# A change to a kernel

A Trainium2 kernel in raw Bass. Each change is traced through the code before it is run; then its result is given, and at the end why.

## The inputs

From the reference program:

~~~python
kernel_name = 'mk_vit_tower_cls_d1_tok_img768_r4_a2165b'
~~~

The reference program's inputs, by name, type and shape:

~~~text
x: float32 [64, 3, 224, 224]
cls_tok: float32 [1, 1, 192]
L0_tok_z: float32 [768, 192]
L0_tok_pos_enc: float32 [196, 192]
L0_attn_w_qkv: float32 [576, 192]
L0_attn_w_g0: float32 [288, 96]
L0_attn_w_g1: float32 [288, 96]
L0_attn_w_proj: float32 [192, 192]
L0_attn_b_proj: float32 [192]
L0_ffn_Wg: float32 [128, 192]
L0_ffn_e_bias: float32 [128]
L0_ffn_W_gate_up: float32 [128, 192, 928]
L0_ffn_W_down: float32 [128, 464, 192]
L0_ffn_Wsg: float32 [192, 928]
L0_ffn_Wsu: float32 [192, 928]
L0_ffn_Wsd: float32 [928, 192]
~~~

## The kernel

This version passes the check below. Parts that the changes do not touch are left out, as marked.

~~~python
import concourse.bass as bass
from concourse import mybir
from contextlib import ExitStack
IMAGES, CHANNELS, SIDE, PATCH = 64, 3, 224, 16
GRID = SIDE // PATCH
PATCHES = GRID * GRID
TOKENS = PATCHES + 1
DIM = 192
HALF = DIM // 2
HEADS, HEAD_DIM, HEAD_PAD = 8, 24, 32
SCALE = float(HEAD_DIM) ** -0.5
ROWS = 99
PADDED = 2 * ROWS
FEATURES = CHANNELS * PATCH * PATCH
FCHUNKS = FEATURES // 128
TILE_IMAGES = 8
TILES = IMAGES // TILE_IMAGES
TROWS = TILE_IMAGES * GRID
EXPERTS, TOP, CAP, EHID = 128, 6, 192, 464
ECHUNK, ECHUNKS = 116, 4
SHID, SCHUNKS = 928, 8
ROUTE_SCALE = 2.5
FIRST, REST = 128, 64
SPLIT = 16.0
# ... lines 25 to 31 stand in the diff
UNITS = HEADS + 2
G0, G1 = 0, 5
UNIT_HEAD = {n: h for h, n in enumerate(n for n in range(UNITS) if n not in (G0, G1))}
FF_SLOT = 3
SUM_PARTS, SUM_STEPS = 128, 8
SUM_COLS = NTOK * DIM // SUM_PARTS // SUM_STEPS
# ... lines 38 to 44 left out
class Steps:
    def __init__(self, engine, sem, base=0):
        self.engine, self.sem, self.base, self.n = engine, sem, base, 0
    def link(self, ins, carrier=None):
        self.wait(self.mark(ins))
        if carrier is not None:
            self.engine.sem_inc(carrier, 1)
# ... lines 52 to 57 left out
def need(engine, sem, value):
    if isinstance(value, int) and value <= 0:
        return
    engine.wait_ge(sem, value)
def embed(nc, PS, t, x, cls_tok, z, pos_enc, w_qkv, w_g0, w_g1, w_proj, b_proj, Wg, e_bias,
          Wsg, Wsu, Wsd, hseq, xdisp, out):
# ... lines 64 to 66 left out
    def sem(name):
        return ctx.enter_context(nc.semaphore(name))
    ximg = sb("ximg", [TROWS, 2, CHANNELS, PATCH * SIDE])
    prow = sb("prow", [TROWS, 2, FEATURES])
    patchT = sb("patchT", [128, 2, FCHUNKS, TROWS])
    zw = sb("zw", [128, FCHUNKS, DIM])
    vbuf = sb("vbuf", [TROWS, 2, GRID, DIM])
    hbuf = sb("hbuf", [TROWS, GRID, DIM])
    pos = sb("pos", [TROWS, GRID, DIM])
    prods = sb("prods", [TROWS, 2, 2, 2, DIM])
    y2 = sb("y2", [TROWS, GRID])
    sums = sb("sums", [TROWS, 2, 2, GRID])
    norm = sb("norm", [TROWS, GRID])
    th = sb("th", [TROWS, GRID])
    s = sb("s", [TROWS, GRID])
    x2 = sb("x2", [TROWS, GRID])
    xy = sb("xy", [TROWS, GRID])
    num = sb("num", [TROWS, GRID])
    den = sb("den", [TROWS, GRID])
    alpha = sb("alpha", [TROWS, GRID])
    beta = sb("beta", [TROWS, GRID])
# ... lines 88 to 93 stand in the diff
    n_gate = sb("n_gate", [EXPERTS, DIM])
    ws1 = sb("ws1", [FIRST, 2, SHID])
    ws2 = sb("ws2", [REST, 2, SHID])
    s_loaded = sem("s_loaded")
    s_high, s_low = sem("s_high"), sem("s_low")
    zero_set = sem("zero_set")
# ... lines 100 to 105 stand in the diff
    w_turned = sem("w_turned")
    w_copied = sem("w_copied")
    x_loaded = [sem(f"x_loaded{p}") for p in range(2)]
    rows_sb = sem("rows_sb")
# ... lines 110 to 112 left out
    right_sb = sem("right_sb")
    v_ps = sem("v_ps")
    v_sb = sem("v_sb")
    v_prod = sem("v_prod")
# ... lines 117 to 122 stand in the diff
    pchain = sem("a_pchain")
    carrier = sem("a_carrier")
    pos_ready = sem("pos_ready")
    xsrc = x.rearrange("b c (g p) w -> b g c (p w)", p=PATCH)
    hdst = hseq.rearrange("(i b r g) d -> i r b (g d)", g=GRID, r=GRID, b=TILE_IMAGES)
    UNIT = GRID
    turn = []
    def spread(ap):
        return ap.rearrange("p h d -> p (h d)")
    for k in range(6):
        src = [spread(n_qkv[:, k, c]) for c in range(2)]
        if k < 4:
            w = t["wq"] if k < 2 else t["wk"]
            dst = [w[:, c, k % 2, :, 0:HEAD_DIM] for c in range(2)]
        else:
            dst = [t["wv"][:, c, (k - 4) * HALF:(k - 3) * HALF] for c in range(2)]
        turn.append((src, dst, SCALE if k < 2 else 1.0, HALF))
    for g in range(2):
        for part in range(3):
            turn.append(([spread(n_g[:, g, part])], [t["wg"][:, g, part, :]], SCALE if part == 0 else 1.0, HALF))
    for k in range(2):
# ... lines 144 to 150 stand in the diff
            def load(tile, par):
                images = xsrc[bass.ds(tile * TILE_IMAGES, TILE_IMAGES)]
                for c in range(CHANNELS):
                    sp.dma_start(ximg[:, par, c, :], images[:, :, c, :].rearrange("b g f -> g b f")
                                 ).then_inc(x_loaded[par], 16)
            load(0, 0)
            sp.dma_start(zw[:], z.rearrange("(k p) d -> p k d", p=128)).then_inc(z_loaded, 16)
# ... lines 158 to 177 stand in the diff
                sp.dma_start(ws1[:, kind], w[0:FIRST]).then_inc(s_loaded, 16)
                sp.dma_start(ws2[:, kind], w[FIRST:DIM]).then_inc(s_loaded, 16)
            sp.dma_start(t["wsd"][:], Wsd.rearrange("(j p) d -> p j d", p=ECHUNK)).then_inc(w_kept, 16)
            sp.dma_start(t["bproj"][:], b_proj.rearrange("(a d) -> a d", a=1).broadcast_to([ROWS, DIM])
                         ).then_inc(w_kept, 16)
            sp.dma_start(t["ebias"][:], e_bias.rearrange("(a d) -> a d", a=1).broadcast_to([ROWS, EXPERTS])
# ... lines 184 to 204 stand in the diff
            for w in (n_qkv, n_g, n_p):
                nc.gpsimd.memset(w[:], 0.0).then_inc(spread_set, 1)
            nc.gpsimd.memset(t["ident"][:], 0.0).then_inc(zero_set, 1)
# ... lines 208 to 211 left out
            nc.gpsimd.memset(empty[:], 0.0).then_inc(zero_set, 1)
# ... lines 213 to 217 left out
            nc.gpsimd.affine_select(out=t["ident"][:], in_=t["ident"][:], compare_op=ALU.not_equal, fill=1.0,
                                    base=0, pattern=[[-1, 128]], channel_multiplier=1).then_inc(ident_set, 1)
            nc.gpsimd.affine_select(out=t["tri"][:], in_=t["tri"][:], compare_op=ALU.is_gt, fill=0.0,
                                    base=0, pattern=[[1, ROWS]], channel_multiplier=-1)
            nc.gpsimd.iota(t["sinks"][:], [[HALF, 2]], base=0, channel_multiplier=1,
                           allow_small_or_imprecise_dtypes=True)
            nc.gpsimd.iota(t["rbase"][:], [[-CAP, EXPERTS]], base=int(SLOT_TOP), channel_multiplier=0,
                           allow_small_or_imprecise_dtypes=True)
            chain.link(nc.gpsimd.iota(t["tid"][:], [[ROWS, 2]], base=-SINK, channel_multiplier=1,
                                      allow_small_or_imprecise_dtypes=True))
            pool.wait_ge(v_dot, 1)
            chain.link(nc.gpsimd.tensor_tensor(norm[:], y2[:], halfp[:], ALU.pow))
            nc.gpsimd.tensor_scalar(norm[:], norm[:], 1e-15, None, ALU.max).then_inc(tanh_in, 1)
            pool.wait_ge(tanh_in, 1)
            chain.link(nc.gpsimd.tensor_tensor(x2[:], norm[:], minus1[:], ALU.pow))
            pool.wait_ge(tanh_out, 1)
            chain.link(nc.gpsimd.tensor_tensor(s[:], th[:], x2[:], ALU.mult))
            for w in range(GRID):
                last = nc.gpsimd.tensor_scalar(pos[:, w], pos[:, w], s[:, w:w + 1], None, ALU.mult)
            last.then_inc(pos_ready, 1)
            first = chain.n
            def tile(tl, par, base):
                step = Steps(pool, pchain, base)
                link = step.link
                a, v = sums[:, par, 0], sums[:, par, 1]
                pool.wait_ge(v_dot, 2 + UNIT // 2 * (tl + 1))
                link(nc.gpsimd.tensor_tensor(norm[:], a, halfp[:], ALU.pow), carrier)
                nc.gpsimd.tensor_scalar(norm[:], norm[:], 1e-15, None, ALU.max).then_inc(tanh_in, 1)
                pool.wait_ge(tanh_in, tl + 2)
                link(nc.gpsimd.tensor_tensor(s[:], norm[:], minus1[:], ALU.pow))
                pool.wait_ge(tanh_out, tl + 2)
                link(nc.gpsimd.tensor_tensor(s[:], th[:], s[:], ALU.mult))
                link(nc.gpsimd.tensor_tensor(x2[:], s[:], s[:], ALU.mult))
                link(nc.gpsimd.tensor_tensor(x2[:], x2[:], a, ALU.mult))
                link(nc.gpsimd.tensor_tensor(xy[:], s[:], v, ALU.mult), carrier)
                link(nc.gpsimd.tensor_scalar(xy[:], xy[:], 2.0, 1.0, ALU.mult, ALU.add))
                link(nc.gpsimd.tensor_tensor(num[:], xy[:], y2[:], ALU.add))
                link(nc.gpsimd.tensor_tensor(den[:], x2[:], y2[:], ALU.mult))
                link(nc.gpsimd.tensor_tensor(den[:], den[:], xy[:], ALU.add), carrier)
                link(nc.gpsimd.tensor_scalar(den[:], den[:], 1e-15, None, ALU.max))
                link(nc.gpsimd.tensor_tensor(den[:], den[:], minus1[:], ALU.pow))
# ... lines 259 to 270 stand in the diff
                                    hbuf[:].rearrange("p g d -> p (g d)")).then_inc(h_stored, 16)
                return step.n
            per = tile(0, 0, first)
            assert tile(1, 1, first + per) == per
            with pool.Fori(1, TILES // 2) as k:
                for par in range(2):
                    assert tile(2 * k + par, par, first + per * (2 * k + par)) == per
            pool.wait_ge(h_stored, 16 * TILES)
# ... lines 279 to 286 stand in the diff
                                               t["ident"][0:k, 0:k])
                last.then_inc(w_turned, 1)
            pe.wait_ge(z_loaded, 16)
            def turns(u, par):
                if isinstance(u, int):
                    need(pe, left_sb, u - 1)
                    need(pe, right_sb, u - 1)
# ... lines 294 to 296 left out
                pe.wait_ge(rows_sb, u + 1)
                w = wloc
                for k in range(FCHUNKS):
                    src = prow[:, w % 2, k * 128:(k + 1) * 128]
                    ins = nc.tensor.transpose(PS[:, 2 * (w % 2) + k // 3, (k % 3) * 128:(k % 3) * 128 + TROWS],
                                              src, t["ident"][0:TROWS, 0:TROWS])
# ... lines 303 to 335 stand in the diff
            nc.scalar.activation(th[:], norm[:], ACT.Tanh).then_inc(tanh_out, 1)
            def pair(tl, par, m):
                act.wait_ge(v_ps, UNIT * tl + 2 * m + 2)
                if m == 0:
                    need(act, h_sb, tl - 1)
                nc.scalar.activation(
                    vbuf[:, par, 2 * m:2 * m + 2].rearrange("p w d -> p (w d)"),
                    PS[0:TROWS, 4 + (par * (UNIT // 2) + m) % 2, 0:2 * DIM], ACT.Copy).then_inc(v_sb, 1)
            def rows(tl, par, w):
                need(act, right_ps, UNIT * tl + w - 1)
                nc.scalar.activation(
                    prow[:, w % 2].rearrange("r (f q) -> r f q", q=PATCH),
                    ximg[:, par].rearrange("r c (p w q) -> r (c p) w q", p=PATCH, w=GRID)[:, :, w, :],
                    ACT.Copy).then_inc(rows_sb, 1)
# ... lines 350 to 355 stand in the diff
                    if w + 1 < GRID:
                        rows(tl, par, w + 1)
                    elif tl + 1 < TILES:
                        first_rows(tl + 1)
                    act.wait_ge(left_ps, UNIT * tl + w + 1)
                    nc.scalar.activation(
                        patchT[:, w % 2, 0:3, :],
                        PS[:, 2 * (w % 2), 0:384].rearrange("p (k r) -> p k r", k=3)[:, :, 0:TROWS],
# ... lines 364 to 382 stand in the diff
                    if len(dst.shape) == 3:
                        src = src.rearrange("p (h d) -> p h d", d=HEAD_DIM)
                    last = nc.vector.tensor_scalar(dst, src, scale, None, ALU.mult)
                last.then_inc(w_copied, 1)
            dve.wait_ge(pos_loaded, 16)
            for turn_of in range(2):
                if turn_of:
                    dve.wait_ge(pos_ready, 1)
                nc.vector.tensor_tensor(hbuf[:], pos[:], pos[:], ALU.mult).then_inc(v_prod, 1)
                dve.wait_ge(v_prod, turn_of + 1)
                nc.vector.tensor_reduce(y2[:], hbuf[:], AX.X, ALU.add).then_inc(v_dot, 1)
            def dots(tl, par, m):
                dve.wait_ge(v_sb, UNIT // 2 * tl + m + 1)
                v = vbuf[:, par, 2 * m:2 * m + 2]
                nc.vector.tensor_tensor(prods[:, m % 2, 0], v, v, ALU.mult)
                nc.vector.tensor_tensor(prods[:, m % 2, 1], v, pos[:, 2 * m:2 * m + 2], ALU.mult).then_inc(v_prod, 1)
# ... lines 399 to 428 stand in the diff
    def sb(name, shape, dt=fp32):
        return ctx.enter_context(nc.sbuf_tensor(name, shape, dt))
    def sem(name):
        return ctx.enter_context(nc.semaphore(name))
    zeros = sb("zeros", [SUM_PARTS, SUM_COLS])
# ... lines 434 to 444 left out
    gqk = sb("gqk", [HALF, 2, PADDED])
# ... lines 446 to 466 left out
    tanh = sb("tanh", [ECHUNK, 2, PADDED])
# ... lines 468 to 482 left out
    best = sb("best", [ROWS, 2, 8])
    slot = sb("slot", [ROWS, 2, 2, 8], u32)
    taken = sb("taken", [ROWS, EXPERTS])
# ... lines 486 to 492 stand in the diff
    xt_ps, xt_ready = sem("xt_ps"), sem("xt_ready")
    q_ps, q_ready = sem("q_ps"), sem("q_ready")
    k_ps, k_ready = sem("k_ps"), sem("k_ready")
# ... lines 496 to 520 left out
    c_norm, c_att, c_ffn, c_slot, c_row = (sem(f"c_{n}") for n in ("norm", "att", "ffn", "slot", "row"))
# ... lines 522 to 524 left out
    def tiles(bank, rows, width, used=None):
        return PS[0:rows, bank, 0:2 * width].rearrange("p (t k) -> p t k", t=2)[:, :, 0:used or width]
    def both(ap):
        return ap.unsqueeze(1).broadcast_to([ap.shape[0], 2, ap.shape[1]])
    def steps(engine, step):
        step(0, 0, 0, True, False, down=False)
        step(1, 0, 1, True, True, down=False)
        for s in range(2, 4):
            step(s, s // 2, s % 2, True, True)
        with engine.Fori(2, IMAGES // 2 - 1) as k:
            for par in range(2):
                step(2 * k + par, k, par, True, True)
        step(IMAGES - 2, IMAGES // 2 - 1, 0, True, True)
        step(IMAGES - 1, IMAGES // 2 - 1, 1, True, True, last=True)
        step(IMAGES, IMAGES // 2, 0, False, True)
        step(IMAGES + 1, IMAGES // 2, 1, False, False)
    with nc.Block() as block:
        @block.sync
        def _(sp):
# ... lines 544 to 546 left out
            def load(image, p):
                src = image * PATCHES
                sp.dma_start(hin[1:ROWS, p, 0, :], hseq[bass.ds(src, ROWS - 1), :]).then_inc(h_loaded[p], 16)
                sp.dma_start(hin[0:ROWS - 1, p, 1, :], hseq[bass.ds(src + ROWS - 1, ROWS - 1), :]
                             ).then_inc(h_loaded[p], 16)
            def store(f, p):
                sp.wait_ge(out_ready, f + 1)
                sp.dma_start(out[bass.ds(f * TOKENS, ROWS), :], obuf[:, p, 0, :]).then_inc(stored[p], 16)
                sp.dma_start(out[bass.ds(f * TOKENS + ROWS, ROWS - 1), :], obuf[0:ROWS - 1, p, 1, :]
# ... lines 556 to 569 stand in the diff
            sp.wait_ge(zeroed, 16)
            for p in range(2):
                sp.wait_ge(stored[p], 32 * (IMAGES // 2))
        @block.gpsimd
        def _(pool):
            nc.gpsimd.memset(hin[:], 0.0).then_inc(ready, 1)
            nc.gpsimd.memset(zeros[:], 0.0).then_inc(ready, 1)
# ... lines 577 to 581 left out
            def norm1(a, half, p):
                pool.wait_ge(ve1_ready, a + 1)
                nc.gpsimd.tensor_tensor(rstd1[:], ve1[:], t["mhalf"][:], ALU.pow).then_inc(rstd1_ready, 1)
                pool.wait_ge(h_loaded[p], 32 * (half + 1))
# ... lines 586 to 591 stand in the diff
                    rows = ROWS - tile
                    for k in range(TOP):
                        nc.gpsimd.indirect_dma_start(
                            xdisp[:, :], bass.IndirectOffsetOnAxis(slot[0:rows, p, tile, k:k + 1], 0),
# ... lines 596 to 598 left out
            def step(s, half, par, att, ffn, last=False, down=True):
# ... lines 600 to 602 left out
                if att and not last:
# ... lines 604 to 606 left out
            steps(pool, step)
# ... lines 608 to 611 left out
        def _(pe):
            mm, turn, ident = nc.tensor.matmul, nc.tensor.transpose, t["ident"]
            def product(dst, pairs):
                for n, (l, r) in enumerate(pairs):
                    ins = mm(dst, l, r, start=(n == 0), stop=(n == len(pairs) - 1))
                return ins
            def cols(src, tile):
                return src[:, tile * ROWS:(tile + 1) * ROWS]
            def turn_rows(bank, src, width):
                for c in range(2):
                    for tile in range(2):
                        ins = turn(PS[0:width, bank, c * PADDED + tile * ROWS:c * PADDED + (tile + 1) * ROWS],
                                   src[:, tile, c * width:(c + 1) * width], ident[0:ROWS, 0:ROWS])
                return ins
            def group_qk(bank, g, src):
                for part in range(2):
                    ins = product(PS[0:HALF, bank, part * PADDED:(part + 1) * PADDED],
                                  [(t["wg"][:, g, part, :], src)])
                ins.then_inc(gqk_ps, 1)
            def group_v(bank, g, src):
                for tile in range(2):
                    ins = product(PS[0:ROWS, bank, tile * HALF:(tile + 1) * HALF],
                                  [(cols(src, tile), t["wg"][:, g, 2, :])])
                ins.then_inc(gv_ps, 1)
            def scores(s, n):
                if n >= 2:
                    pe.wait_ge(p_ready, UNITS * s + n - 1)
                elif n == 1:
# ... lines 640 to 648 left out
                for tile in range(2):
                    ins = mm(PS[0:ROWS, n % 2, tile * PADDED:(tile + 1) * PADDED], cols(q, tile), k,
                             start=True, stop=True)
                ins.then_inc(s_ps, 1)
            def turn_probs(s, n):
# ... lines 654 to 656 left out
                for kt in range(2):
                    for tile in range(2):
                        ins = turn(PS[0:ROWS, 2 + n % 2, kt * PADDED + tile * ROWS:kt * PADDED + (tile + 1) * ROWS],
                                   cols(prob[:, n % 2, tile, :], kt), ident[0:ROWS, 0:ROWS])
                ins.then_inc(t_ps, 1)
            def values(s, n):
                pe.wait_ge(t_ready, UNITS * s + n + 1)
                if n in (G0, G1):
                    g = int(n == G1)
                    pe.wait_ge(gv_ready, 2 * s + 1 + g)
                    product(PS[:, 7, 0:PADDED], [(gv[:, kt].rearrange("p h d -> p (h d)"), probT[:, n % 2, kt, :]) for kt in range(2)]
# ... lines 668 to 670 left out
                if h == 0:
                    need(pe, h2_ready, s)
                at, blk = (h % 4) * HEAD_PAD, h // 4
                ins = product(PS[at:at + HEAD_PAD, 4, blk * PADDED:(blk + 1) * PADDED],
# ... lines 675 to 677 left out
            def ffn_chunk(s, j):
                if j >= 2:
                    pe.wait_ge(inter_ready, SCHUNKS * (s - 1) + j - 1)
                elif j == 1:
# ... lines 682 to 684 left out
                for kind in range(2):
                    ins = product(PS[0:ECHUNK, 5 + j % 2, kind * PADDED:(kind + 1) * PADDED],
# ... lines 687 to 690 left out
            def down_part(s, first, end):
                if first == 0:
                    pe.wait_ge(inter_ready, SCHUNKS * (s - 1))
                for m in range(first, end):
                    tile, j = m // SCHUNKS, m % SCHUNKS
                    ins = mm(PS[0:ROWS, 6, tile * DIM:(tile + 1) * DIM], cols(inter[:, j, :], tile), t["wsd"][:, j, :],
# ... lines 697 to 699 left out
            def turn_tokens(a):
                pe.wait_ge(xn_ready, a + 1)
                need(pe, hx_ready, 2 * a)
                turn_rows(7, xn[:].rearrange("p t c h d -> p t (c h d)"), 128).then_inc(xt_ps, 1)
            turn_tokens(0)
            def step(s, half, par, att, ffn, last=False, down=True):
                if down:
                    down_part(s, 0, DOWN_PARTS[0])
                if att:
                    pe.wait_ge(xt_ready, s + 1)
                    need(pe, p_ready, UNITS * s)
                    for blk in range(2):
                        ins = product(PS[:, 0, blk * PADDED:(blk + 1) * PADDED],
                                      [(t["wq"][:, c, blk].rearrange("p h d -> p (h d)"), xT[:, c, :]) for c in range(2)])
                    ins.then_inc(q_ps, 1)
                if att:
                    need(pe, t_ready, UNITS * s)
                    group_qk(3, 0, xT[:, 0, :])
                    for blk in range(2):
                        ins = product(PS[:, 1, blk * PADDED:(blk + 1) * PADDED],
                                      [(t["wk"][:, c, blk].rearrange("p h d -> p (h d)"), xT[:, c, :]) for c in range(2)])
                    ins.then_inc(k_ps, 1)
                if ffn:
                    pe.wait_ge(yt_ready, s)
                    for tile in range(2):
                        ins = product(PS[0:ROWS, 4, tile * DIM:(tile + 1) * DIM],
                                      [(cols(yT[:, c, :], tile), t["wp"][:, c, :]) for c in range(2)])
                    ins.then_inc(proj_ps, 1)
                if att:
                    for tile in range(2):
                        ins = product(PS[0:ROWS, 2, tile * DIM:(tile + 1) * DIM],
                                      [(cols(xT[:, c, :], tile), t["wv"][:, c, :]) for c in range(2)])
# ... lines 732 to 735 left out
                for n in range(UNITS + 2):
# ... lines 737 to 741 left out
                    if ffn:
                        if n == 1:
                            pe.wait_ge(xn2_ready, s)
                            need(pe, count_used, s - 1)
                            for at, width, col in ((0, FIRST, 0), (FIRST, REST, PADDED)):
                                for tile in range(2):
                                    ins = turn(PS[0:width, 5, col + tile * ROWS:col + (tile + 1) * ROWS],
                                               xrow[:, 1 - par, tile, at:at + width], ident[0:ROWS, 0:ROWS])
                            ins.then_inc(x2t_ps, 1)
                        if n == FF_SLOT:
                            pe.wait_ge(x2t_ready, s)
                            need(pe, out_ready, s - 1)
                            for tile in range(2):
                                ins = product(PS[0:ROWS, 6, tile * EXPERTS:(tile + 1) * EXPERTS],
                                              [(cols(x1, tile), t["wgate1"][:]), (cols(x2, tile), t["wgate2"][:])])
# ... lines 757 to 770 left out
                    if ffn and n == UNITS + 1:
# ... lines 772 to 774 left out
                        first, second = mask[:, 0, :], mask[0:ROWS - 1, 1, :]
                        product(PS[0:ROWS, 5, 0:EXPERTS], [(tri[:], first)])
                        product(PS[0:ROWS, 5, EXPERTS:2 * EXPERTS], [(ones[:], first), (tri[0:ROWS - 1, :], second)])
                        product(PS[0:ROWS, 5, 2 * EXPERTS:3 * EXPERTS],
                                [(ones[:], first), (ones[0:ROWS - 1, :], second)]).then_inc(count_ps, 1)
                    if att and n == UNITS + 1:
                        if not last:
                            turn_tokens(s + 1)
                        values(s, UNITS - 1)
            steps(pe, step)
        @block.scalar
        def _(act):
            act.wait_ge(ready, READY)
            def copy(dst, src):
                return nc.scalar.activation(dst, src, ACT.Copy)
            def group_values():
                return copy(gv[:, :, :, 0:HEAD_DIM],
                            tiles(7, ROWS, HALF).rearrange("p t (h d) -> p t h d", d=HEAD_DIM))
# ... lines 793 to 796 left out
            def step(s, half, par, att, ffn, last=False, down=True):
                if att:
# ... lines 799 to 804 left out
                    copy(vn[:, :, :, 0:HEAD_DIM], tiles(2, ROWS, DIM).rearrange("p t (h d) -> p t h d", d=HEAD_DIM)
# ... lines 806 to 808 left out
                for n in range(UNITS + 2):
# ... lines 810 to 816 left out
                    if ffn and n == FF_SLOT:
                        act.wait_ge(logit_ps, s)
                        nc.scalar.activation(elog[:], tiles(6, ROWS, EXPERTS), ACT.Exp, scale=-1.0
                                             ).then_inc(elog_ready, 1)
                    if ffn and FF_SLOT <= n < FF_SLOT + SCHUNKS:
                        j = n - FF_SLOT
                        act.wait_ge(ff_ps, SCHUNKS * (s - 1) + j + 1)
                        nc.scalar.activation(tanh[:, j % 2, :], PS[0:ECHUNK, 5 + j % 2, 0:PADDED], ACT.Tanh,
                                             scale=0.5 / SPLIT).then_inc(tanh_ready, 1)
# ... lines 826 to 836 left out
                if att and not last:
                    turned_tokens(s + 1)
            steps(act, step)
        @block.vector
        def _(dve):
            V = nc.vector
# ... lines 843 to 846 left out
            def stats(chain, src, st, mv, ve, done):
                for tile in range(2):
                    last = V.bn_stats(st[:, tile], src[:, tile])
                chain.link(last, carrier)
                for tile in range(2):
                    last = V.bn_aggr(mv[:, tile], st[:, tile])
                chain.link(last)
                V.tensor_scalar(ve[:], mv[:, :, 1], 1e-5, None, ALU.add).then_inc(done, 1)
# ... lines 855 to 859 left out
            def norm1_apply(a, p, chain):
                dve.wait_ge(rstd1_ready, a + 1)
                need(dve, xt_ps, a)
                for tile in range(2):
                    last = V.tensor_scalar(xn[:, tile].rearrange("p c h d -> p (c h) d")[:, :, 0:HEAD_DIM],
                                           hin[:, p, tile].rearrange("p (h d) -> p h d", d=HEAD_DIM), mv1[:, tile, 0:1], rstd1[:, tile:tile + 1],
                                           ALU.subtract, ALU.mult)
                last.then_inc(xn_ready, 1)
                assert chain.n == N_NORM
            def normalise_and_gate(s, n, j):
# ... lines 870 to 872 left out
                if j is not None:
                    bank = 5 + j % 2
# ... lines 875 to 883 left out
                if j is not None:
                    ffn_chain.wait(gated_ready)
                    V.tensor_tensor(inter[:, j, :], gated[:, j % 2, :], u, ALU.mult).then_inc(inter_ready, 1)
# ... lines 887 to 908 left out
            def weigh(f):
                link = row_chain.link
# ... lines 911 to 923 left out
            def place_tokens(s):
                link = ffn_chain.link
# ... lines 926 to 929 left out
            def choose_slots(f, p, piece):
# ... lines 931 to 943 left out
                if piece == 3:
                    V.tensor_scalar(slot[:, p], best[:], -1.0, SLOT_TOP, ALU.mult, ALU.add).then_inc(slot_ready, 1)
            ffn_chain = chain_att = row_chain = parf = None
            def step(s, half, par, att, ffn, last=False, down=True):
# ... lines 948 to 953 left out
                if att:
                    dve.wait_ge(gqk_ps, 2 * s + 1)
                    V.tensor_copy(gqk[:], tiles(3, HALF, PADDED)).then_inc(gqk_ready, 1)
# ... lines 957 to 960 left out
                if ffn:
                    dve.wait_ge(proj_ps, s)
                    dve.wait_ge(hb_ready, s)
                    V.tensor_tensor(h2[:, parf], tiles(4, ROWS, DIM), hb[:, parf], ALU.add).then_inc(h2_ready, 1)
                    dve.wait_ge(h2_ready, s)
                    stats(ffn_chain, h2[:, parf], stats2, mv2, ve2, ve2_ready)
                for n in range(UNITS + 2):
# ... lines 968 to 971 left out
                    if att and n == 4:
                        dve.wait_ge(gqk_ps, 2 * s + 2)
                        V.tensor_copy(gqk[:], tiles(7, HALF, PADDED)).then_inc(gqk_ready, 1)
# ... lines 975 to 1002 left out
                    if att and n == 3:
                        dve.wait_ge(hx_ps, 2 * s + 1)
                        V.tensor_copy(hxT[:, 0], PS[:, 7, 0:PADDED])
                        V.tensor_tensor(cur[:], xT[:, 1], PS[:, 7, 0:PADDED], ALU.add).then_inc(hx_ready, 1)
# ... lines 1007 to 1021 left out
                if att:
                    dve.wait_ge(heads_ps, s + 1)
                    V.tensor_tensor(yT[:], tiles(4, 128, PADDED), hxT[:], ALU.add).then_inc(yt_ready, 1)
# ... lines 1025 to 1031 left out
def experts(nc, PS, t, Wgu, Wd, xdisp, out, out2):
# ... lines 1033 to 1035 left out
    def sem(name):
        return ctx.enter_context(nc.semaphore(name))
# ... lines 1038 to 1083 left out
    def pair(w, p, m):
        return w[:, p, :, 2 * m * ECHUNK:2 * (m + 1) * ECHUNK]
    with nc.Block() as block:
        @block.sync
        def _(sp):
# ... lines 1089 to 1105 left out
            def step(e, q, b):
# ... lines 1107 to 1117 left out
        def _(pe):
            mm, turn, ident = nc.tensor.matmul, nc.tensor.transpose, t["ident"]
            def product(dst, pairs):
                for n, (l, r) in enumerate(pairs):
                    ins = mm(dst, l, r, start=(n == 0), stop=(n == len(pairs) - 1))
                return ins
# ... lines 1124 to 1157 left out
            def step(e, q, b):
# ... lines 1159 to 1167 left out
        def _(act):
            def copy(dst, src, scale=1.0):
                return nc.scalar.activation(dst, src, ACT.Copy, scale=scale)
            def high_up(q, b, m):
# ... lines 1172 to 1175 left out
                copy(pair(w2hl[0:REST], p, m), pair(w2, d, m), SPLIT).then_inc(high_w[m], 1)
            def high_rows(e, p):
# ... lines 1178 to 1180 left out
                copy(x2lh[REST:2 * REST, p], PS[0:REST, BX, CAP:2 * CAP]).then_inc(high_x, 1)
            def silu(e, m):
                act.wait_ge(up_ps, 2 * e + m + 1)
                nc.scalar.activation(act_g[:, m], PS[0:ECHUNK, BG + m, 0:2 * CAP].rearrange("p (j s) -> p j s", j=2),
                                     ACT.Silu, scale=1.0 / SPLIT).then_inc(silu_sb, 1)
            high_rows(0, 0)
            high_up(0, 0, 0)
            def step(e, q, b):
# ... lines 1189 to 1199 left out
        def _(dve):
            V = nc.vector
            def low_up(e, b, m):
# ... lines 1203 to 1205 left out
                V.scalar_tensor_tensor(pair(w2hl[REST:2 * REST], p, m), pair(w2, d, m), SPLIT,
                                       pair(w2hl[0:REST], p, m), ALU.mult, ALU.subtract).then_inc(low_w[m], 1)
# ... lines 1208 to 1212 left out
            def gate(e, p, m):
# ... lines 1214 to 1216 left out
                V.tensor_tensor(inter[:, p, 2 * m:2 * m + 2], act_g[:, m], PS[0:ECHUNK, BU + m, 0:2 * CAP].rearrange(
                    "p (j s) -> p j s", j=2), ALU.mult).then_inc(gate_sb, 1)
# ... lines 1219 to 1231 left out
            def step(e, q, b):
# ... lines 1233 to 1246 left out
        def _(pool):
            def add(e, q, b):
# ... lines 1249 to 1257 left out
            def merge():
# ... lines 1259 to 1261 left out
                wide = [ap.rearrange("n d -> (n d)").rearrange("(r f) -> r f", f=2048) for ap in (out[0:NTOK], out2)]
                nc.gpsimd.dma_start(wide[0], wide[1], max_dma_last_dim=8192, accum_op=ALU.add).then_inc(merged, 16)
                pool.wait_ge(merged, 16)
            def step(e, q, b):
# ... lines 1266 to 1271 left out
def program(nc, x, cls_tok, z, pos_enc, w_qkv, w_g0, w_g1, w_proj, b_proj, Wg, e_bias, Wgu, Wd, Wsg, Wsu, Wsd, out):
    with ExitStack() as ctx:
        hseq = nc.dram_tensor("hseq", [IMAGES * PATCHES, DIM], fp32, kind="Internal").ap()
        xdisp = nc.dram_tensor("xdisp", [SLOTS, XCOLS], fp32, kind="Internal").ap()
        out2 = nc.dram_tensor("out2", [NTOK, DIM], fp32, kind="Internal").ap()
# ... lines 1277 to 1313 left out
~~~

## The check

Each version is built for the chip and then run in the instruction-level simulator with its race detector on. The run must end, and the outputs must be finite and agree with the reference within bounds. A version can fail by a data race, a semaphore race, a deadlock, NaN or inf, wrong values, a read of memory that it has not written, or a refusal by the build. The simulator fills memory that was never written with NaN and refuses most reads of bytes that still belong to an earlier tile.

## Change 1, to the kernel above

~~~diff
--- before.py
+++ after.py
@@ -25,7 +25,8 @@
 SLOTS = EXPERTS * CAP
 XCOLS = DIM + EXPERTS + 1
 NTOK = IMAGES * TOKENS
-FILL_PARTS, FILL_CHUNKS, FILL_STEPS = 128, 96, 8
+FILL_PARTS, FILL_CHUNKS, FILL_STEPS, FILL_FIRST = 128, 96, 8, 5
+FILL_EACH = FILL_CHUNKS // FILL_STEPS
 FILL_COLS = SLOTS * XCOLS // FILL_PARTS // FILL_CHUNKS
 SINK = NTOK
 SLOT_TOP = 32768.0
@@ -88,6 +89,9 @@
     halfp = sb("halfp", [TROWS, GRID])
     minus1 = sb("minus1", [TROWS, GRID])
     empty = sb("empty", [FILL_PARTS, FILL_COLS])
+    r_qkv = vbuf[0:HALF, 1, 0:6]
+    r_g = vbuf[0:HALF, 1, 6:9].rearrange("p k d -> p (k d)").rearrange("p (g k d) -> p g k d", g=2, k=3)
+    r_p = vbuf[0:HALF, 1, 9:11]
     n_qkv = sb("n_qkv", [HALF, 6, 2, 4, HEAD_PAD])
     n_g = sb("n_g", [HALF, 2, 3, 4, HEAD_PAD])
     n_p = sb("n_p", [HALF, 2, 2, 4, HEAD_PAD])
@@ -100,6 +104,7 @@
     spread_set = sem("spread_set")
     ident_set = sem("ident_set")
     w_loaded = sem("w_loaded")
+    w_spread = sem("w_spread")
     z_loaded = sem("z_loaded")
     w_kept = sem("w_kept")
     pos_loaded = sem("pos_loaded")
@@ -117,6 +122,8 @@
     v_dot = sem("v_dot")
     tanh_in = sem("tanh_in")
     tanh_out = sem("tanh_out")
+    ab_ready = sem("ab_ready")
+    pb_sb = sem("pb_sb")
     h_sb = sem("h_sb")
     h_stored = sem("h_stored")
     filled = sem("filled")
@@ -144,7 +151,8 @@
         turn.append(([spread(n_p[:, k, c]) for c in range(2)],
                      [t["wp"][:, c, k * HALF:(k + 1) * HALF] for c in range(2)], 1.0, HALF))
     turn.append(([n_gate[:, 0:FIRST], n_gate[:, FIRST:DIM]], [t["wgate1"][:], t["wgate2"][0:REST]], 1.0, EXPERTS))
-    W_LOADS, W_KEPT = 15, 3
+    W_LOADS, W_KEPT = 5, 3
+    JOIN = {10: range(0, 3), 11: range(3, 7), 12: range(7, 11), 13: range(11, GRID)}
     with nc.Block() as block:
         @block.sync
         def _(sp):
@@ -158,20 +166,10 @@
             sp.dma_start(pos[:].rearrange("p w d -> p (w d)"),
                          pos_enc.rearrange("(g w) d -> g (w d)", w=GRID).unsqueeze(1).broadcast_to(
                              [GRID, TILE_IMAGES, GRID * DIM])).then_inc(pos_loaded, 16)
-            sp.wait_ge(spread_set, 3)
-            for k in range(6):
-                sp.dma_start(n_qkv[:, k].rearrange("p c h d -> p (c h) d")[:, :, 0:HEAD_DIM],
-                             w_qkv[k * HALF:(k + 1) * HALF].rearrange("p (h d) -> p h d", d=HEAD_DIM)
-                             ).then_inc(w_loaded, 16)
+            sp.dma_start(r_qkv, w_qkv.rearrange("(k p) d -> p k d", p=HALF)).then_inc(w_loaded, 16)
             for g, w in enumerate((w_g0, w_g1)):
-                for k in range(3):
-                    sp.dma_start(n_g[:, g, k, :, 0:HEAD_DIM],
-                                 w[k * HALF:(k + 1) * HALF].rearrange("p (h d) -> p h d", d=HEAD_DIM)
-                                 ).then_inc(w_loaded, 16)
-            for k in range(2):
-                sp.dma_start(n_p[:, k].rearrange("p c h d -> p (c h) d")[:, :, 0:HEAD_DIM],
-                             w_proj[k * HALF:(k + 1) * HALF].rearrange("p (h d) -> p h d", d=HEAD_DIM)
-                             ).then_inc(w_loaded, 16)
+                sp.dma_start(r_g[:, g], w.rearrange("(k p) d -> p k d", p=HALF)).then_inc(w_loaded, 16)
+            sp.dma_start(r_p, w_proj.rearrange("(k p) d -> p k d", p=HALF)).then_inc(w_loaded, 16)
             sp.dma_start(n_gate[:], Wg).then_inc(w_loaded, 16)
             load(1, 1)
             for kind, w in enumerate((Wsg, Wsu)):
@@ -184,21 +182,14 @@
                          ).then_inc(w_kept, 16)
             sp.wait_ge(zero_set, 10)
             slots = xdisp.rearrange("(p n) c -> p (n c)", p=FILL_PARTS).rearrange("p (k f) -> p k f", k=FILL_CHUNKS)
-            each = FILL_CHUNKS // FILL_STEPS
-            def fill(step):
-                sp.dma_start(slots[:, step * each:(step + 1) * each],
-                             empty[:].unsqueeze(1).broadcast_to([FILL_PARTS, each, FILL_COLS])).then_inc(filled, 16)
-            fill(0)
-            sp.dma_start(out[SINK:SINK + CAP].rearrange("(t p) d -> p t d", t=2),
-                         empty[0:HALF, 0:2 * DIM].rearrange("p (t d) -> p t d", t=2)).then_inc(filled, 16)
-            for k in range(TILES // 2 - 1):
-                for par in range(2):
-                    sp.wait_ge(rows_sb, UNIT * (2 * k + par + 1))
-                    load(2 * k + 2 + par, par)
-                    fill(2 * k + par + 1)
-            fill(FILL_STEPS - 1)
+            for tile in range(2, TILES):
+                sp.wait_ge(rows_sb, UNIT * (tile - 1))
+                load(tile, tile % 2)
+            for step in range(FILL_FIRST):
+                sp.dma_start(slots[:, step * FILL_EACH:(step + 1) * FILL_EACH],
+                             empty[:].unsqueeze(1).broadcast_to([FILL_PARTS, FILL_EACH, FILL_COLS])).then_inc(filled, 16)
             sp.wait_ge(w_kept, 16 * W_KEPT)
-            sp.wait_ge(filled, 16 * (FILL_STEPS + 1))
+            sp.wait_ge(filled, 16 * FILL_FIRST)
         @block.gpsimd
         def _(pool):
             chain = Steps(pool, pchain)
@@ -259,12 +250,7 @@
                 link(nc.gpsimd.tensor_tensor(alpha[:], num[:], s[:], ALU.mult))
                 link(nc.gpsimd.tensor_tensor(alpha[:], alpha[:], den[:], ALU.mult), carrier)
                 link(nc.gpsimd.tensor_scalar(beta[:], x2[:], -1.0, 1.0, ALU.mult, ALU.add))
-                link(nc.gpsimd.tensor_tensor(beta[:], beta[:], den[:], ALU.mult))
-                need(pool, h_stored, 16 * tl)
-                wide = [TROWS, GRID, DIM]
-                nc.gpsimd.tensor_tensor(vbuf[:, par], vbuf[:, par], alpha[:].unsqueeze(2).broadcast_to(wide), ALU.mult)
-                link(nc.gpsimd.tensor_tensor(hbuf[:], pos[:], beta[:].unsqueeze(2).broadcast_to(wide), ALU.mult))
-                nc.gpsimd.tensor_tensor(hbuf[:], hbuf[:], vbuf[:, par], ALU.add).then_inc(h_sb, 1)
+                nc.gpsimd.tensor_tensor(beta[:], beta[:], den[:], ALU.mult).then_inc(ab_ready, 1)
                 pool.wait_ge(h_sb, tl + 1)
                 pool.sem_inc(carrier, 1)
                 nc.gpsimd.dma_start(hdst[bass.ds(tl, 1)].rearrange("i r b f -> (i r) b f"),
@@ -279,8 +265,10 @@
         @block.tensor
         def _(pe):
             pe.wait_ge(ident_set, 1)
-            pe.wait_ge(w_loaded, 16 * W_LOADS)
-            for n, (srcs, _, _, k) in enumerate(turn):
+            def turn_weight(n):
+                srcs, _, _, k = turn[n]
+                if n == 0:
+                    pe.wait_ge(w_spread, 1)
                 need(pe, w_copied, n - 1)
                 for m, src in enumerate(srcs):
                     last = nc.tensor.transpose(PS[0:src.shape[1], 6 + n % 2, m * 128:m * 128 + k], src,
@@ -303,33 +291,42 @@
                     if k == 2:
                         ins.then_inc(left_ps, 1)
                 ins.then_inc(right_ps, 1)
-            def product(u, w):
+            def product(u, w, pair):
                 pe.wait_ge(left_sb, u + 1)
                 pe.wait_ge(right_sb, u + 1)
                 if w % 2 == 0:
-                    pair = (u - w) // 2 + w // 2 if isinstance(u, int) else u_pair + w // 2
                     need(pe, v_sb, pair - 1)
-                bank = 4 + (par_pairs + w // 2) % 2
                 for k in range(FCHUNKS):
                     ins = nc.tensor.matmul(PS[0:TROWS, bank, (w % 2) * DIM:(w % 2 + 1) * DIM],
                                            patchT[:, w % 2, k, :], zw[:, k, :], start=(k == 0), stop=(k == FCHUNKS - 1))
                 ins.then_inc(v_ps, 1)
-            def tile(tl, par):
-                nonlocal wloc, u_pair, par_pairs
-                u_pair = UNIT // 2 * tl
-                par_pairs = par * (UNIT // 2)
+            def tile(tl, par, first=False, last=False):
+                nonlocal wloc, bank
                 for w in range(GRID):
                     wloc = w
                     turns(UNIT * tl + w, par)
                     if w:
-                        product(UNIT * tl + w - 1, w - 1)
-                product(UNIT * tl + GRID - 1, GRID - 1)
-            wloc = u_pair = par_pairs = 0
-            for tl in range(2):
-                tile(tl, tl)
-            with pe.Fori(1, TILES // 2) as k:
+                        bank = 4 + (par * (UNIT // 2) + (w - 1) // 2) % 2
+                        product(UNIT * tl + w - 1, w - 1, UNIT // 2 * tl + (w - 1) // 2)
+                    elif not first:
+                        bank = 4 + ((1 - par) * (UNIT // 2) + (GRID - 1) // 2) % 2
+                        product(UNIT * tl - 1, GRID - 1, 0)
+                    if first:
+                        turn_weight(w)
+                if first:
+                    turn_weight(GRID)
+                if last:
+                    bank = 4 + (par * (UNIT // 2) + (GRID - 1) // 2) % 2
+                    product(UNIT * tl + GRID - 1, GRID - 1, 0)
+            wloc = bank = 0
+            assert len(turn) == GRID + 1
+            tile(0, 0, first=True)
+            tile(1, 1)
+            with pe.Fori(1, TILES // 2 - 1) as k:
                 for par in range(2):
                     tile(2 * k + par, par)
+            tile(TILES - 2, 0)
+            tile(TILES - 1, 1, last=True)
         @block.scalar
         def _(act):
             act.wait_ge(tanh_in, 1)
@@ -350,6 +347,15 @@
             def first_rows(tl):
                 act.wait_ge(x_loaded[tl % 2], 16 * CHANNELS * (tl // 2 + 1))
                 rows(tl, tl % 2, 0)
+            def tanh(tl):
+                act.wait_ge(tanh_in, tl + 2)
+                nc.scalar.activation(th[:], norm[:], ACT.Tanh).then_inc(tanh_out, 1)
+            def weigh_pos(tl, cols):
+                if cols[0] == 0:
+                    act.wait_ge(ab_ready, tl + 1)
+                    need(act, h_stored, 16 * tl)
+                for w in cols:
+                    nc.scalar.activation(hbuf[:, w], pos[:, w], ACT.Copy, scale=beta[:, w:w + 1]).then_inc(pb_sb, 1)
             def tile(tl):
                 par = tl % 2
                 for w in range(GRID):
@@ -364,19 +370,28 @@
                         ACT.Copy).then_inc(left_sb, 1)
                     if w and w % 2 == 0:
                         pair(tl, par, w // 2 - 1)
-                pair(tl, par, GRID // 2 - 1)
-                act.wait_ge(tanh_in, tl + 2)
-                nc.scalar.activation(th[:], norm[:], ACT.Tanh).then_inc(tanh_out, 1)
+                    if tl:
+                        if w == 1:
+                            pair(tl - 1, 1 - par, GRID // 2 - 1)
+                        if w == 6:
+                            tanh(tl - 1)
+                        if w in JOIN:
+                            weigh_pos(tl - 1, JOIN[w])
             first_rows(0)
             for tl in range(TILES):
                 tile(tl)
+            pair(TILES - 1, 1, GRID // 2 - 1)
+            tanh(TILES - 1)
+            weigh_pos(TILES - 1, range(GRID))
             act.wait_ge(s_loaded, 64)
             nc.scalar.activation(t["ws1h"][:], ws1[:], ACT.Copy, scale=SPLIT)
             nc.scalar.activation(t["ws2hl"][0:REST], ws2[:], ACT.Copy, scale=SPLIT).then_inc(s_high, 1)
         @block.vector
         def _(dve):
             dve.wait_ge(zero_set, 10)
-            for n, (_, dsts, scale, k) in enumerate(turn):
+            dve.wait_ge(spread_set, 3)
+            def copy_weight(n):
+                _, dsts, scale, k = turn[n]
                 dve.wait_ge(w_turned, n + 1)
                 for m, dst in enumerate(dsts):
                     src = PS[0:dst.shape[0], 6 + n % 2, m * 128:m * 128 + k]
@@ -399,30 +414,58 @@
             def sum_up(tl, par, m):
                 dve.wait_ge(v_prod, 2 + UNIT // 2 * tl + m + 1)
                 nc.vector.tensor_reduce(sums[:, par, :, 2 * m:2 * m + 2], prods[:, m % 2], AX.X, ALU.add).then_inc(v_dot, 1)
-            def tile(tl, par):
+            def join(tl, par, cols):
+                for w in cols:
+                    dve.wait_ge(pb_sb, UNIT * tl + w + 1)
+                    last = nc.vector.scalar_tensor_tensor(hbuf[:, w], vbuf[:, par, w], alpha[:, w:w + 1], hbuf[:, w],
+                                                          ALU.mult, ALU.add)
+                if cols[-1] == GRID - 1:
+                    last.then_inc(h_sb, 1)
+            def tile(tl, par, first=False):
                 for w in range(GRID):
                     dve.wait_ge(right_ps, UNIT * tl + w + 1)
                     nc.vector.tensor_copy(
                         patchT[:, w % 2, 3:6, :],
                         PS[:, 2 * (w % 2) + 1, 0:384].rearrange("p (k r) -> p k r", k=3)[:, :, 0:TROWS]
                     ).then_inc(right_sb, 1)
+                    if first:
+                        copy_weight(w)
+                    else:
+                        if w == 0:
+                            sum_up(tl - 1, 1 - par, GRID // 2 - 2)
+                        if w == 2:
+                            dots(tl - 1, 1 - par, GRID // 2 - 1)
+                        if w == 3:
+                            sum_up(tl - 1, 1 - par, GRID // 2 - 1)
                     if w > 2 and w % 2 == 1:
                         dots(tl, par, w // 2 - 1)
                     if w > 2 and w % 2 == 0:
                         sum_up(tl, par, w // 2 - 2)
-                sum_up(tl, par, GRID // 2 - 2)
-                dots(tl, par, GRID // 2 - 1)
-                sum_up(tl, par, GRID // 2 - 1)
-            for tl in range(2):
-                tile(tl, tl)
+                    if not first and w in JOIN:
+                        join(tl - 1, 1 - par, JOIN[w])
+                if first:
+                    copy_weight(GRID)
+            dve.wait_ge(w_loaded, 16 * W_LOADS)
+            nc.vector.tensor_copy(n_qkv[:].rearrange("p k c h d -> p (k c h) d")[:, :, 0:HEAD_DIM],
+                                  r_qkv.rearrange("p k (h d) -> p (k h) d", d=HEAD_DIM))
+            nc.vector.tensor_copy(n_g[:].rearrange("p g k h d -> p (g k h) d")[:, :, 0:HEAD_DIM],
+                                  r_g.rearrange("p g k (h d) -> p (g k h) d", d=HEAD_DIM))
+            nc.vector.tensor_copy(n_p[:].rearrange("p k c h d -> p (k c h) d")[:, :, 0:HEAD_DIM],
+                                  r_p.rearrange("p k (h d) -> p (k h) d", d=HEAD_DIM)).then_inc(w_spread, 1)
+            tile(0, 0, first=True)
+            tile(1, 1)
             with dve.Fori(1, TILES // 2) as k:
                 for par in range(2):
                     tile(2 * k + par, par)
+            sum_up(TILES - 1, 1, GRID // 2 - 2)
+            dots(TILES - 1, 1, GRID // 2 - 1)
+            sum_up(TILES - 1, 1, GRID // 2 - 1)
             dve.wait_ge(s_high, 1)
             nc.vector.scalar_tensor_tensor(t["ws1l"][:], ws1[:], SPLIT, t["ws1h"][:], ALU.mult, ALU.subtract)
             nc.vector.scalar_tensor_tensor(t["ws2hl"][REST:2 * REST], ws2[:], SPLIT, t["ws2hl"][0:REST],
                                            ALU.mult, ALU.subtract).then_inc(s_low, 1)
             dve.wait_ge(s_low, 1)
+            join(TILES - 1, 1, range(GRID))
     ctx.close()
 def layer(nc, PS, t, cls_tok, hseq, xdisp, out, out2):
     ctx = ExitStack()
@@ -486,7 +529,7 @@
     ready = sem("b_ready")
     h_loaded = [sem(f"h_loaded{p}") for p in range(2)]
     cls_in = sem("cls_in")
-    zeroed = sem("zeroed")
+    zeroed, cleared = sem("zeroed"), sem("cleared")
     ve1_ready = sem("ve1_ready")
     rstd1_ready, hb_ready = sem("rstd1_ready"), sem("hb_ready")
     xn_ready = sem("xn_ready")
@@ -556,14 +599,21 @@
                              ).then_inc(stored[p], 16)
             load(0, 0)
             load(1, 1)
-            flat = out2.rearrange("n d -> (n d)").rearrange("(p f) -> p f", p=SUM_PARTS)
-            sp.dma_start(flat.rearrange("p (k f) -> p k f", k=SUM_STEPS),
-                         zeros[:].unsqueeze(1).broadcast_to([SUM_PARTS, SUM_STEPS, SUM_COLS])).then_inc(zeroed, 16)
+            done, parts = FILL_FIRST * FILL_EACH, FILL_CHUNKS - FILL_FIRST * FILL_EACH
+            sp.dma_start(xdisp.rearrange("(p n) c -> p (n c)", p=FILL_PARTS).rearrange(
+                "p (k f) -> p k f", k=FILL_CHUNKS)[:, done:], zeros[:, 0:FILL_COLS].unsqueeze(1).broadcast_to(
+                    [FILL_PARTS, parts, FILL_COLS])).then_inc(cleared, 16)
+            def clear_sum():
+                flat = out2.rearrange("n d -> (n d)").rearrange("(p f) -> p f", p=SUM_PARTS)
+                sp.dma_start(flat.rearrange("p (k f) -> p k f", k=SUM_STEPS),
+                             zeros[:].unsqueeze(1).broadcast_to([SUM_PARTS, SUM_STEPS, SUM_COLS])).then_inc(zeroed, 16)
             def step(s, half, par, att, ffn, last=False, down=True):
                 if att and not (isinstance(s, int) and s >= IMAGES - 2):
                     sp.wait_ge(xn_ready, s + 1)
                     sp.wait_ge(hb_ready, s + 1)
                     load(s + 2, par)
+                if isinstance(s, int) and s == 1:
+                    clear_sum()
                 if down:
                     store(s - 2, par)
             steps(sp, step)
@@ -586,6 +636,8 @@
                 need(pool, h2_ready, a - 1)
                 nc.gpsimd.tensor_tensor(hb[:, p], hin[:, p], both(t["bproj"][:]), ALU.add).then_inc(hb_ready, 1)
             def dispatch(f, p):
+                if isinstance(f, int) and f == 0:
+                    pool.wait_ge(cleared, 16)
                 pool.wait_ge(slot_ready, f + 1)
                 pool.sem_inc(carrier, 1)
                 for tile in range(2):
~~~

### Trace

1. Hunks, in order.
 - Constants: `FILL_FIRST` = 5, `FILL_EACH` = 12.
 - Views `r_qkv`, `r_g`, `r_p` over `vbuf[0:96, 1, 0:11]`.
 - Semaphores `w_spread`, `ab_ready`, `pb_sb`, later `cleared`.
 - `W_LOADS` 15 to 5, and `JOIN`.
 - SP: dense weight loads, input loads first, five fills, no write of `out[SINK:SINK+CAP]`.
 - Pool: the three wide operations leave, and `beta` raises `ab_ready`.
 - PE: weight transposes inside tile 0 (banks 6, 7), product 13 deferred into the next tile (banks 4, 5).
 - ACT: `tanh`, `weigh_pos` on `hbuf`, deferred `pair`.
 - DVE: spread copies, `copy_weight`, `join`, deferred sums.
 - Layer: the remaining `xdisp` chunks, `clear_sum`, and a wait in `dispatch`.

2. Weight staging. `vbuf` is [112, 2, 14, 192]. `r_qkv` takes 6 slots of 192. `r_g` takes 3 x 192 = 576 = 2 x 3 x 96, and `r_p` takes 2. The loads number 1 + 2 + 1 + 1 (`n_gate`) = 5, so `dve.wait_ge(w_loaded, 16 * W_LOADS)` is the full 80. The spread copies match: 48, 24 and 16 groups of 24 on both sides. DVE waits `spread_set` 3 first, so Pool's memsets precede the copies. PE reads `n_qkv` and `n_gate` after `w_spread`, which DVE raises after the 80.

3. Can tile 1's image data overwrite the staging before it is read? `pair(1, 1, 0)` waits `v_ps` 16. PE reaches that after `turn_weight(0)` waited for `w_spread`, hence after the copies. Ordered.

4. Weight transposes. `turn` has 6 + 6 + 2 + 1 = 15 = `GRID + 1` entries, so the assert holds. `turn_weight(n)` needs `w_copied` n-1, which frees bank 6 + n%2. PE trip w runs turns(w), product(w-1), turn_weight(w). DVE trip w runs right copy w, then `copy_weight(w)`. Product(w-1) needs `right_sb` w, given in DVE trip w-1. At w = 3 DVE's `dots` 0 needs `v_sb` 1, from ACT's trip 2 after product(1), which PE issued in its trip 2. No cycle. Entry 14 follows the loop on both engines.

5. Deferred product. At tile tl, w = 0, PE runs turns(14tl), then product 13 of the previous tile. For tl = 1 the bank is 4 + (0 + 6)%2 = 4, and ACT reads `4 + (par*7+m)%2` with par 0, m 6: also 4. For tl = 2 both give 4 + (7+6)%2 = 5. Product(0) of tile 1 is pair 7, bank 5, needs `v_sb` 6, so pair 5 has left bank 5. `patchT` reuse: PE order is turns(u-1), product(u-2), turns(u), so `left_ps` for u follows the reader of that half; the Trainium skill's TensorE page says matmuls complete in program order. `Fori(1, 3)` covers tiles 2 to 5; 6 and 7 are static, and 7 closes its last product.

6. ACT, Pool and DVE at tile tl. ACT w = 1 evacuates pair 6 of tl-1; DVE w = 2 runs its `dots` and w = 3 its sum, taking `v_dot` to 2 + 7tl, Pool's threshold. Pool raises `tanh_in` tl+1; ACT w = 6 answers. Pool then raises `ab_ready` tl, met at ACT w = 10. Neither DVE before w = 10 nor PE needs that answer earlier. The last tile does the same in a tail: DVE finishes the sums, ACT `tanh(7)` and `weigh_pos(7)`, then `s_high`, then DVE's `join`. No deadlock.

7. `hbuf`, `alpha`, `vbuf`. ACT writes `hbuf` after `ab_ready` and `h_stored` 16*tl, so the previous store has landed. DVE joins column w after `pb_sb` 14tl + w + 1, and the final column raises `h_sb`. `alpha` precedes `beta` on a linked chain and reaches DVE through `ab_ready` and `pb_sb`. Pool rewrites `alpha` and `beta` only after `wait_ge(h_sb, tl + 1)`. `pair(tl, par, 0)` needs `h_sb` tl-1, so join(tl-2) has read that `vbuf` half. Operand legality: `scale=beta[:, w:w+1]` is a per-partition pointer, which the skill's ScalarE page allows. `scalar_tensor_tensor` takes SBUF inputs all starting at partition 0.

8. `prods`. At w = 3 of a later tile, `sum_up(tl-1, .., 6)` reads `prods[:, 0]`, and next `dots(tl, par, 0)` writes `prods[:, 0]`. Is that write after read ordered? The `v_sb` wait stems from product(1), which needs only DVE's w = 1 copies, so no semaphore orders it. Both run on VectorE, which the skill describes as a strict FIFO whose next operation starts only after the pipe empties, with the last input consumed first. Its warning concerns a read of a fresh write, the opposite hazard. A residual risk if the detector demands a completion wait here, otherwise benign.

9. Input loads. `load(tile, tile % 2)` waits `rows_sb` 14*(tile-1): every read of tile-2's `ximg` half is done. Tile 2 waits 14, tile 7 waits 84. ACT keeps producing rows without the fills, so SP moves on.

10. `xdisp`. Embed fills chunks 0 to 59, waited by `16 * FILL_FIRST`. The layer writes 60 to 95 from `zeros[:, 0:642]` (SUM_COLS is 2364). `zeros` fed a DMA at the same point before; SP's opening wait is in left-out lines. `dispatch(0)` waits `cleared` 16 before scattering; the early steps carry Python integers, so the `isinstance` guard is met. `clear_sum` runs at s = 1, and the closing `wait_ge(zeroed, 16)` has its producer.

11. The removed write of `out[SINK:SINK+CAP]`. Who now writes rows 12608 to 12799? `store` writes rows below NTOK only, `merge` touches `out[0:NTOK]`. So nobody printed does. Does anything read them? The expert `add` and its index and bounds are left out. `out2` is [NTOK, DIM], with no sink rows at all, and receives partial sums to be merged; empty slots aimed there could only be skipped by a bound. That suggests, without proving, that the sink rows are unused. If `add` accumulates into them in `out`, it would read unwritten memory.

12. Weighing. Every printed handshake of the new pipeline closes. The riskiest new access is the staging in `vbuf`, closed by `pe.wait_ge(w_spread, 1)`. Two doubts remain: the unwritten sink rows, whose use stands in left-out lines, and the same-engine write after read on `prods`. Neither is shown to fail, so the forecast is a pass with moderate confidence.

Verdict before the run: it passes the check (chance of passing: 62 in 100).

### Result

The version failed with a data race.

~~~text
RaceCondition: Single-core race (core 0)
WRITE(prods) without proper synchronization with prior op READ(prods) which is DVE instruction #70, but this WRITE is only synchronized with DVE instructions through #68.
Prior Instruction I-2872 : DVE TensorReduce wait:S[v_prod]>=9 out=[dt.float32@sums_set+12:[[56, 112], [14, 2], [1, 2]]] in=[dt.float32@prods_set:[[1536, 112], [192, 4], [1, 192]]] op=AluOpType.add axis=AxisListType.X  update:S[v_dot]++1
Current Instruction I-2874 : DVE TensorTensor wait:S[v_sb]>=8 out=[dt.float32@prods_set:[[1536, 112], [1, 384]]] in=[dt.float32@vbuf_set+2688:[[5376, 112], [1, 384]], dt.float32@vbuf_set+2688:[[5376, 112], [1, 384]]] op=AluOpType.mult 
~~~

## Trying a fix

Step 8 names it: `sum_up(0, 0, 6)` (`v_prod` >= 9, instruction #70) reads `prods[:, 0]`, and `dots(1, 1, 0)` (`v_sb` >= 8) writes it, ordered only through #68. The write needs that sum's completion, `v_dot` at 2 + 7tl, only for `m == 0`.

~~~diff
--- before.py
+++ after.py
@@ -408,4 +408,6 @@
                 nc.vector.tensor_reduce(y2[:], hbuf[:], AX.X, ALU.add).then_inc(v_dot, 1)
             def dots(tl, par, m):
+                if m == 0:
+                    dve.wait_ge(v_dot, 2 + UNIT // 2 * tl)
                 dve.wait_ge(v_sb, UNIT // 2 * tl + m + 1)
                 v = vbuf[:, par, 2 * m:2 * m + 2]
~~~

Before `dots(tl, par, 0)` exactly 2 + 7tl increments of `v_dot` have been issued, so the wait ends, at tile 0 and inside the loop too. Other `dots` calls follow their buffer's last sum through a later `right_sb` copy, the product and `v_sb`. No deadlock is added. The main risk is a hidden second fault, chiefly the unwritten sink rows of `out`, whose use rests on left-out lines. Chance of passing: 77 in 100.

The patched version passed the check.

The pass bears out the missing order on `prods[:, 0]` and the added wait as its cure; the patched version was not run on a chip. `dve.wait_ge(v_dot, 2 + UNIT // 2 * tl)` waits for the completion of exactly the last reader. At tile 0 it asks only for the two `y2` sums. The pipeline of the change stays whole.

## Why change 1 failed

The deciding rule comes from the message: on VectorE, program order alone does not order a write after a read; the reader's completion has to reach the write through a wait or an explicit drain.

In the passing kernel two chains carried that completion. ACT waited for `tanh_in` at the end of each tile, and Pool raised it after the tile's last sum, so the next tile's `v_sb` followed that sum. The sum also stood before DVE's copies at w = 0 and w = 1 of the next tile, whose `right_sb` the product behind that `v_sb` waits for.

The change broke both. It moved `tanh` to w = 6, after the `pair` that raises `v_sb`, and it moved the sum to w = 3, after those two copies.

Chip harm is not settled: the stale reads on VectorE that the Trainium skill reports are reads after writes.

The trace in hindsight. Step 8 found the exact pair, "no semaphore orders it", then called it "otherwise benign". It assumed that strict FIFO issue and an emptied pipe order the write after the read. The skill's VectorE page limits that: the DRAIN is a start-to-start gap, not a data-visibility fence, and an operation that is not held starts earlier.

The printed code gave only a hint of the checker's demand. DVE waits on `v_prod` between its own multiply and its own reduce, so program order was not trusted there, but that pair is a read after write and does not by itself show the demand for a write after a read. Comparing the old and new places of `act.wait_ge(tanh_in, tl + 2)`, and of the last `sum_up` against the `right_sb` copies, would have shown that both chains were lost.

Step 12's "Neither is shown to fail" is therefore wrong for `prods`. Step 6 checked the moved `tanh` only for deadlock, never for the order it used to carry.

The sink-row doubt of step 11 stands unchanged in the patched version, which passed, so it is no fault under this check.

To carry over. When a change moves a wait past an instruction whose increment another engine waits on, as `tanh_in` past the `pair` that raises `v_sb`, or moves a buffer's reader past the instruction whose increment carried its completion, as the last sum past the `right_sb` copies, recheck the write-after-read order of each reused buffer slot, same-engine pairs on VectorE included.
